# A change to a kernel

A Trainium2 kernel in raw Bass. Each change is traced through the code before it is run; then its result is given, and at the end why.

## The inputs

From the reference program:

~~~python
kernel_name = 'mk_dlrm_tower_d1_rec_r8_40f16d'
~~~

The reference program's inputs, by name, type and shape:

~~~text
r_dense_output: float32 [512, 128]
ids: int32 [512, 26]
tbl_0: float32 [1000, 128]
tbl_1: float32 [12500, 128]
tbl_2: float32 [1250, 128]
tbl_3: float32 [1000, 128]
tbl_4: float32 [125000, 128]
tbl_5: float32 [1250, 128]
tbl_6: float32 [12500, 128]
tbl_7: float32 [1000, 128]
tbl_8: float32 [1000, 128]
tbl_9: float32 [1250, 128]
tbl_10: float32 [1250, 128]
tbl_11: float32 [12500, 128]
tbl_12: float32 [1250, 128]
tbl_13: float32 [1000, 128]
tbl_14: float32 [12500, 128]
tbl_15: float32 [1250, 128]
tbl_16: float32 [1250, 128]
tbl_17: float32 [1000, 128]
tbl_18: float32 [12500, 128]
tbl_19: float32 [1000, 128]
tbl_20: float32 [1250, 128]
tbl_21: float32 [1250, 128]
tbl_22: float32 [12500, 128]
tbl_23: float32 [1250, 128]
tbl_24: float32 [12500, 128]
tbl_25: float32 [12500, 128]
W_top1: float32 [607, 512]
b_top1: float32 [512]
W_top2: float32 [512, 256]
b_top2: float32 [256]
W_top3: float32 [256, 1]
~~~

## The kernel

This version passes the check below.

~~~python
from contextlib import ExitStack
import concourse.bass as bass
from concourse import mybir
F32 = mybir.dt.float32
F32R = mybir.dt.float32r
BF16 = mybir.dt.bfloat16
I32 = mybir.dt.int32
ALU = mybir.AluOpType
ACT = mybir.ActivationFunctionType
P = 128
D = 128
BATCH = 512
TILES = BATCH // P
ROWS = [1000, 12500, 1250, 1000, 125000, 1250, 12500, 1000, 1000, 1250, 1250, 12500, 1250, 1000, 12500, 1250, 1250,
        1000, 12500, 1000, 1250, 1250, 12500, 1250, 12500, 12500]
TABLES = len(ROWS)
SLOTS = 32
USED = TABLES + 1
H1, H2 = 512, 256
HOT_FROM = [(0, 0), (3, 0), (7, 0), (8, 0), (13, 0), (17, 0), (19, 0), (2, 0)]
ONEHOT = [f for f, _ in HOT_FROM]
FROM = [t * P for _, t in HOT_FROM]
NHOT = len(ONEHOT)
FULL = FROM.count(0)
ORDER = ONEHOT + [f for f in range(TABLES) if f not in ONEHOT]
HOT_IN = [sum(first <= t for _, first in HOT_FROM) for t in range(TILES)]
TP = 125
DEPTH = [ROWS[f] // TP for f in ONEHOT]
DEPTHS = (8, 10)
MAXDEPTH = max(DEPTHS)
PARTS = [[(0, d // 2), (d // 2, d)] if j == 0 else [(0, d)] for j, d in enumerate(DEPTH)]
PARTS_BEFORE = [sum(len(p) for p in PARTS[:j]) for j in range(NHOT + 1)]
BY_SCALAR = [2 if j % 3 == 1 else 1 for j in range(NHOT)]
SCALAR_BEFORE = [sum(BY_SCALAR[:j]) for j in range(NHOT + 1)]
HOT_BEFORE = [sum(DEPTH[:j]) - SCALAR_BEFORE[j] for j in range(NHOT + 1)]
SLOT_FEATURE = [0] + [1 + f for f in ORDER]
QUAD = 4
ROW_UNITS = [[range(q, min(q + QUAD, TABLES)) for q in range(HOT_IN[t], TABLES, QUAD)] for t in range(TILES)]
GROUPS = P // QUAD
CHUNK = 8
CHUNKS = GROUPS // CHUNK
PITCH = 128
GCOLS = USED - 1
GROWS = (QUAD - 1) * SLOTS + USED
PAIRS = USED * (USED - 1) // 2
KT = 3
KP = PAIRS // KT
GRAM_BANK_TILE = TILES - 2
WARM_UP = 11
RAW_RING, SPLIT_RING, IDS_RING, HOT_RING, X_RING = 3, 2, 3, 6, 4
HOT_S_RING = SPLIT_RING * max(BY_SCALAR)
def packed_blocks():
    half, b = 14, 7
    blocks = [((g0, 1, ng), (f0, 0, nf)) for g0, ng, f0, nf in
              [(half, USED - half, 0, half), (b, b, 0, b), (3 * b, USED - 3 * b, half, b)]]
    for r in range(1, b):
        m = sum(1 for i in range(4) if i * b + r < USED)
        blocks.append(((r, b, m), (0, b, r)))
    return blocks
def packed_pairs():
    return [(g0 + i * gs, f0 + i * fs + j)
            for (g0, gs, ng), (f0, fs, nf) in packed_blocks() for i in range(ng) for j in range(nf)]
def schedule():
    rows = [[("rows", t, u) for u in range(len(ROW_UNITS[t]))] for t in range(TILES)]
    gram = [[("gram", t, c) for c in range(CHUNKS)] for t in range(TILES)]
    early = rows[0] + rows[1]
    steps = [("hot", 0, 0)]
    for j in range(1, FULL):
        steps += [("hot", j, 0)] + early[j - 1:j] * (j < FULL - 2)
    steps += early[FULL - 3:FULL]
    late = [("hot", j, 0) for j in range(FULL, NHOT)]
    for step in (late, gram[0][0:2], early[FULL:FULL + 1], gram[0][2:3], early[FULL + 1:], gram[0][3:4], "turn 0",
                 gram[1], "pairs 0", "turn 1", "l1 0", "pairs 1", "l2 0", rows[2][:-1], "l3 0", rows[2][-1:], "l1 1",
                 gram[2], "turn 2", "l2 1", rows[3][:3], "pairs 2", rows[3][3:], "l3 1",
                 gram[3], "turn 3", "l1 2", "pairs 3", "l1 3", "l2 2", "l2 3", "l3 2", "l3 3"):
        if isinstance(step, str):
            kind, t = step.split()
            step = [(kind, int(t), 0)]
        steps += step
    return steps
STEPS = schedule()
X_UNITS = [s for s in STEPS if s[0] in ("hot", "rows", "pairs")]
X_INDEX = {s: n for n, s in enumerate(X_UNITS)}
def banks():
    at, n = [], 0
    for kind, _, _ in STEPS:
        if kind == "gram":
            n = 0
        elif kind in ("hot", "rows", "pairs"):
            at.append(n % X_RING)
            n += 1
    return at
X_BANK = banks()
BY_VECTOR = [s[0] == "pairs" or (s[0] == "rows" and n > X_INDEX[("hot", NHOT - 1, 0)] + 1 and s[2] % 2 == 1)
             for n, s in enumerate(X_UNITS)]
def copies(n, by_vector):
    return BY_VECTOR[:n].count(by_vector)
def in_gram_bank(before):
    chunks = [n for n, s in enumerate(s for s in STEPS if s[0] == "gram") if s in STEPS[:before] and n % 2 == 0]
    return chunks[-1] + 1 if chunks else 0
def units_for(t, c):
    before = STEPS[:STEPS.index(("gram", t, c))]
    return 1 + max([n for n, s in enumerate(X_UNITS) if s in before and
                    (c == 0 and (s[0] == "hot" and FROM[s[1]] <= t * P or s[:2] == ("rows", t)) or c % 2 == 0 and X_BANK[n] >= 2)] or [-1])
def build(nc, gather_ids, hot_ids, consts, tables, dense_t, w_dense, w_dense2, w_pairs, b1, w2, b2, w3, out):
    with ExitStack() as ctx:
        def sb(name, shape, dt=F32):
            return ctx.enter_context(nc.sbuf_tensor(name, shape, dt))
        def psum(name, shape, dt=F32):
            return ctx.enter_context(nc.psum_tensor(name, shape, dt))
        def sem(name):
            return ctx.enter_context(nc.semaphore(name))
        idx = sb("idx", [P, TILES, TABLES], I32)
        ident_s = sb("ident", [P, P])
        ident = ident_s[:]
        numbers = sb("numbers", [TP, 4 * MAXDEPTH])
        row_number, minus_row_number = [
            {d: numbers[:, (i + s) * MAXDEPTH:(i + s + 1) * MAXDEPTH] for i, d in enumerate(DEPTHS)} for s in (0, 2)]
        rows = sb("rows", [P, TILES, TABLES - HOT_IN[0], D])
        raw = sb("raw", [TP, RAW_RING, MAXDEPTH, D])
        hi = sb("hi", [TP, SPLIT_RING, MAXDEPTH, D], F32R)
        lo = sb("lo", [TP, SPLIT_RING, MAXDEPTH, D], F32R)
        ids_b = sb("ids_b", [TP, IDS_RING, BATCH], I32)
        hot = sb("hot", [TP, HOT_RING, BATCH], F32R)
        hot_s = sb("hot_s", [TP, HOT_S_RING, BATCH], F32R)
        distance = sb("distance", [TP, BATCH])
        zeros = sb("zeros", [P, BATCH // 2])
        dense = sb("dense", [P, BATCH])
        x_t = sb("x_t", [P, BATCH, SLOTS])
        prod = sb("prod", [P, 2, GCOLS, GROUPS])
        PW = 4 * 7 * (SLOTS + 1)
        prod_b = sb("prod_b", [P, PW])
        packed = sb("packed", [P, 2, PAIRS])
        z_t = sb("z_t", [P, 2, KT, P])
        wd = sb("wd", [P, H1])
        wd2 = sb("wd2", [P, H1])
        wds = sb("wds", [P, H1])
        wp = sb("wp", [P, KT, H1])
        w2s = sb("w2s", [P, H1 // P, H2])
        w3s = sb("w3s", [P, H2 // P])
        b2s = sb("b2s", [P, H2 // P])
        h1 = sb("h1", [P, 2, H1])
        h2 = sb("h2", [P, 2, H2])
        y = sb("y", [1, BATCH])
        ps_g = [psum(f"ps_g{i}", [P, CHUNK, PITCH]) for i in range(2)]
        ps_x = [psum(f"ps_x{i}", [P, BATCH])[:] for i in range(2)]
        ps_x += [ps_g[0][:, i * (CHUNK // 2):(i + 1) * (CHUNK // 2), :].rearrange("p c n -> p (c n)") for i in range(2)]
        ps_l23 = psum("ps_l23", [P, 512])
        ps_l1 = psum("ps_l1", [P, H1])
        ps_l23 = [ps_x[2] if t == GRAM_BANK_TILE else ps_l23[:] for t in range(TILES)]
        idx_in = sem("idx_in")
        numbers_in = sem("numbers_in")
        ident_in = sem("ident_in")
        raw_in = [[sem(f"raw_in{r}_{i}") for i in range(max(len(p) for p in PARTS[r::RAW_RING]))] for r in range(RAW_RING)]
        ids_in = [sem(f"ids_in{i}") for i in range(IDS_RING)]
        dense_in = sem("dense_in")
        wd_in = sem("wd_in")
        wp_in = sem("wp_in")
        w2_in = sem("w2_in")
        rows_in = [[sem(f"rows_in{t}_{u}") for u in range(len(ROW_UNITS[t]))] for t in range(TILES)]
        pad_set = sem("pad_set")
        dense_set = sem("dense_set")
        ones_set = sem("ones_set")
        prod_set = sem("prod_set")
        wd_summed = sem("wd_summed")
        hi_ready = sem("hi_ready")
        lo_ready = sem("lo_ready")
        hot_ready = sem("hot_ready")
        hot_used = sem("hot_used")
        hot_s_ready = sem("hot_s_ready")
        distance_ready = sem("distance_ready")
        zeros_set = sem("zeros_set")
        x_ready = sem("x_ready")
        x_copied = {False: sem("x_copied_by_scalar"), True: sem("x_copied_by_vector")}
        gram_ready = sem("gram_ready")
        gram_copied = sem("gram_copied")
        turned = sem("turned")
        pairs_packed = sem("pairs_packed")
        l1_ready = sem("l1_ready")
        h1_ready = sem("h1_ready")
        l2_ready = sem("l2_ready")
        h2_ready = sem("h2_ready")
        l3_ready = sem("l3_ready")
        y_ready = sem("y_ready")
        out_done = sem("out_done")
        def x_places(unit):
            kind, a, u = unit
            bank = ps_x[X_BANK[X_INDEX[unit]]]
            if kind == "hot":
                return x_t[:, FROM[a]:, 1 + a], bank[:, FROM[a]:]
            g = ROW_UNITS[a][u]
            return (x_t[:, a * P:(a + 1) * P, 1 + g[0]:1 + g[-1] + 1],
                    bank[:, 0:len(g) * P].rearrange("d (s b) -> d b s", b=P))
        NBLOCKS = len(packed_blocks())
        block = ctx.enter_context(nc.Block())
        @block.sync
        def _(sp):
            sp.dma_start(idx[:], gather_ids).then_inc(idx_in, 16)
            def load_table(j):
                if j >= RAW_RING:
                    sp.wait_ge(lo_ready, PARTS_BEFORE[j - RAW_RING + 1])
                for i, (a, b) in enumerate(PARTS[j]):
                    sp.dma_start(raw[:, j % RAW_RING, a:b, :],
                                 tables[ONEHOT[j]].rearrange("(p k) d -> p k d", p=TP)[:, a:b, :]
                                 ).then_inc(raw_in[j % RAW_RING][i], 16)
            def load_ids(j):
                if j >= IDS_RING:
                    sp.wait_ge(hot_ready, HOT_BEFORE[j - IDS_RING + 1])
                    sp.wait_ge(hot_s_ready, SCALAR_BEFORE[j - IDS_RING + 1])
                sp.dma_start(ids_b[:, j % IDS_RING, :],
                             hot_ids[j:j + 1, :].to_broadcast([TP, BATCH])).then_inc(ids_in[j % IDS_RING], 16)
            load_ids(0)
            sp.dma_start(numbers[:], consts[0:TP, P:]).then_inc(numbers_in, 16)
            load_table(0)
            for j in range(1, NHOT):
                load_table(j)
                load_ids(j)
                if j == 1:
                    sp.dma_start(ident_s[:], consts[:, 0:P]).then_inc(ident_in, 16)
                    sp.dma_start(dense[:], dense_t).then_inc(dense_in, 16)
                if j == NHOT - 1:
                    sp.dma_start(wd[:], w_dense).then_inc(wd_in, 16)
                    sp.dma_start(wd2[:], w_dense2).then_inc(wd_in, 16)
                    sp.dma_start(wp[0:KP, :, :], w_pairs.rearrange("(k p) n -> p k n", p=KP)).then_inc(wp_in, 16)
                    sp.dma_start(wp[KP:KP + 1, KT - 1, :], b1).then_inc(wp_in, 16)
                    sp.dma_start(w2s[:], w2.rearrange("(k p) n -> p k n", p=P)).then_inc(w2_in, 16)
                    sp.dma_start(w3s[:], w3).then_inc(w2_in, 16)
                    sp.dma_start(b2s[:], b2).then_inc(w2_in, 16)
            sp.wait_ge(y_ready, TILES)
            sp.dma_start(out, y[:]).then_inc(out_done, 16)
            sp.wait_ge(out_done, 16)
        @block.gpsimd
        def _(pool):
            pool.wait_ge(idx_in, 16)
            for t in range(TILES):
                for u, unit in enumerate(ROW_UNITS[t]):
                    for g in unit:
                        pool.indirect_dma_start(rows[:, t, g - HOT_IN[0], :], None, tables[ORDER[g]],
                                                bass.IndirectOffsetOnAxis(idx[:, t, g:g + 1], 0)
                                                ).then_inc(rows_in[t][u], 16)
        @block.tensor
        def _(pe):
            def x_bank(unit):
                n = X_INDEX[unit]
                chunks = in_gram_bank(STEPS.index(unit))
                if X_BANK[n] >= 2 and chunks:
                    pe.wait_ge(gram_copied, QUAD * chunks)
                if X_BANK[n] in X_BANK[:n]:
                    m = max(m for m in range(n) if X_BANK[m] == X_BANK[n])
                    pe.wait_ge(x_copied[BY_VECTOR[m]], copies(m + 1, BY_VECTOR[m]))
                return ps_x[X_BANK[n]]
            def hot_rows(j):
                bank = x_bank(("hot", j, 0))
                for k in range(DEPTH[j]):
                    for i, (a, b) in enumerate(PARTS[j]):
                        if k == a:
                            pe.wait_ge(hi_ready, PARTS_BEFORE[j] + i + 1)
                            pe.wait_ge(lo_ready, PARTS_BEFORE[j] + i + 1)
                    n, ks = HOT_BEFORE[j] + k, k - (DEPTH[j] - BY_SCALAR[j])
                    if ks < 0:
                        pe.wait_ge(hot_ready, n + 1)
                        one_hot = hot[:, n % HOT_RING, :]
                    else:
                        pe.wait_ge(hot_s_ready, SCALAR_BEFORE[j] + ks + 1)
                        one_hot = hot_s[:, (SCALAR_BEFORE[j] + ks) % HOT_S_RING, :]
                    pe.matmul(bank[:, FROM[j]:], hi[:, j % SPLIT_RING, k, :], one_hot[:, FROM[j]:],
                              start=(k == 0), stop=False)
                    last = pe.matmul(bank[:, FROM[j]:], lo[:, j % SPLIT_RING, k, :], one_hot[:, FROM[j]:],
                                     start=False, stop=(k == DEPTH[j] - 1))
                    if ks < 0:
                        last.then_inc(hot_used, 1)
                last.then_inc(x_ready, 1)
            def gathered_rows(t, u):
                bank = x_bank(("rows", t, u))
                pe.wait_ge(ident_in, 16)
                pe.wait_ge(rows_in[t][u], 16 * len(ROW_UNITS[t][u]))
                for i, g in enumerate(ROW_UNITS[t][u]):
                    last = pe.transpose(bank[:, i * P:(i + 1) * P], rows[:, t, g - HOT_IN[0], :], ident)
                last.then_inc(x_ready, 1)
            def gram(t, c):
                units = units_for(t, c)
                for by_vector in (False, True):
                    if copies(units, by_vector):
                        pe.wait_ge(x_copied[by_vector], copies(units, by_vector))
                if t == 0 and c == 0:
                    pe.wait_ge(pad_set, 1)
                    pe.wait_ge(dense_set, 1)
                x = x_t[:, t * P:(t + 1) * P, :].rearrange("d (i q) s -> d i q s", q=QUAD)
                n = t * CHUNKS + c
                if n >= 2:
                    pe.wait_ge(gram_copied, QUAD * (n - 1))
                for i in range(CHUNK):
                    last = pe.matmul(ps_g[n % 2][0:GROWS, i, 0:QUAD * GCOLS],
                                     x[:, c * CHUNK + i, :, :].rearrange("d q s -> d (q s)")[:, 0:GROWS],
                                     x[:, c * CHUNK + i, :, 1:USED], start=True, stop=True)
                last.then_inc(gram_ready, 1)
            def turn_pairs(t):
                bank = x_bank(("pairs", t, 0))
                pe.wait_ge(pairs_packed, NBLOCKS * (t + 1))
                for k in range(KT):
                    last = pe.transpose(bank[0:KP, k * P:(k + 1) * P], packed[:, t % 2, k * KP:(k + 1) * KP], ident)
                last.then_inc(x_ready, 1)
            def layer1(t):
                if t == 0:
                    pe.wait_ge(wd_summed, 1)
                    pe.wait_ge(wp_in, 32)
                    pe.wait_ge(ones_set, 1)
                if t >= 1:
                    pe.wait_ge(h1_ready, t)
                for k in range(-1, KT):
                    if k == 0:
                        pe.wait_ge(x_copied[True], copies(X_INDEX[("pairs", t, 0)] + 1, True))
                    for n in range(H1 // P):
                        o, cols = ps_l1[:, n * P:(n + 1) * P], slice(n * P, (n + 1) * P)
                        if k < 0:
                            pe.matmul(o, wds[:, cols], dense[:, t * P:(t + 1) * P], start=(n == 0), stop=False,
                                      skip_group_check=True)
                        else:
                            kp = KP + (k == KT - 1)
                            last = pe.matmul(o, wp[0:kp, k, cols], z_t[0:kp, t % 2, k, :], start=False,
                                             stop=(k == KT - 1), skip_group_check=True)
                last.then_inc(l1_ready, 1)
            def layer2(t):
                if t == 0:
                    pe.wait_ge(w2_in, 48)
                elif t == GRAM_BANK_TILE:
                    pe.wait_ge(gram_copied, QUAD * (CHUNKS * TILES - 1))
                else:
                    pe.wait_ge(y_ready, t - 1 if t - 1 == GRAM_BANK_TILE else t)
                pe.wait_ge(h1_ready, t + 1)
                for n in range(H2 // P):
                    for k in range(H1 // P):
                        last = pe.matmul(ps_l23[t][:, n * P:(n + 1) * P], w2s[:, k, n * P:(n + 1) * P],
                                         h1[:, t % 2, k * P:(k + 1) * P], start=(k == 0), stop=(k == H1 // P - 1))
                last.then_inc(l2_ready, 1)
            def layer3(t):
                pe.wait_ge(h2_ready, (H2 // P) * (t + 1))
                for k in range(H2 // P):
                    last = pe.matmul(ps_l23[t][0:1, 384:384 + P], w3s[:, k:k + 1], h2[:, t % 2, k * P:(k + 1) * P],
                                     start=(k == 0), stop=(k == H2 // P - 1))
                last.then_inc(l3_ready, 1)
            pe.wait_ge(zeros_set, 1)
            for _ in range(WARM_UP):
                pe.matmul(ps_l1[:], zeros[:].bitcast(BF16)[:, 0:P], zeros[:].bitcast(BF16), start=True, stop=True)
            for kind, a, u in STEPS:
                if kind == "hot":
                    hot_rows(a)
                elif kind == "rows":
                    gathered_rows(a, u)
                elif kind == "gram":
                    gram(a, u)
                elif kind != "turn":
                    {"pairs": turn_pairs, "l1": layer1, "l2": layer2, "l3": layer3}[kind](a)
        @block.scalar
        def _(act):
            def high_part(j):
                if j >= SPLIT_RING:
                    act.wait_ge(x_ready, X_INDEX[("hot", j - SPLIT_RING, 0)] + 1)
                for i, (a, b) in enumerate(PARTS[j]):
                    act.wait_ge(raw_in[j % RAW_RING][i], 16 * len([m for m in range(j % RAW_RING, j + 1, RAW_RING)
                                                                     if i < len(PARTS[m])]))
                    act.activation(hi[:, j % SPLIT_RING, a:b, :], raw[:, j % RAW_RING, a:b, :],
                                   ACT.Copy).then_inc(hi_ready, 1)
            def one_hot(j):
                act.wait_ge(ids_in[j % IDS_RING], 16 * (j // IDS_RING + 1))
                if j == 0:
                    act.wait_ge(numbers_in, 16)
                for ks in range(BY_SCALAR[j]):
                    k = DEPTH[j] - BY_SCALAR[j] + ks
                    n = SCALAR_BEFORE[j] + ks
                    if n >= 1:
                        act.wait_ge(hot_s_ready, n)
                    act.activation(distance[:, FROM[j]:], ids_b[:, j % IDS_RING, FROM[j]:], ACT.Abs,
                                   bias=minus_row_number[DEPTH[j]][:, k:k + 1]).then_inc(distance_ready, 1)
                    act.wait_ge(distance_ready, n + 1)
                    act.activation(hot_s[:, n % HOT_S_RING, FROM[j]:], distance[:, FROM[j]:], ACT.Relu, bias=1.0,
                                   scale=-2.0).then_inc(hot_s_ready, 1)
            def copy_x(unit):
                n = X_INDEX[unit]
                if BY_VECTOR[n]:
                    return
                act.wait_ge(x_ready, n + 1)
                to, bank = x_places(unit)
                act.activation(to, bank, ACT.Copy).then_inc(x_copied[False], 1)
            def copy_gram(t, c):
                if t >= 2 and c == 0:
                    act.wait_ge(turned, t - 1)
                n = t * CHUNKS + c
                if n == 0:
                    act.wait_ge(prod_set, 1)
                act.wait_ge(gram_ready, n + 1)
                for q in range(QUAD):
                    p = slice(q * SLOTS, min((q + 1) * SLOTS, GROWS))
                    act.activation(prod[p, t % 2, :, c * CHUNK:(c + 1) * CHUNK].rearrange("p g i -> p i g"),
                                   ps_g[n % 2][p, :, q * GCOLS:(q + 1) * GCOLS], ACT.Copy).then_inc(gram_copied, 1)
            def relu1(t):
                act.wait_ge(l1_ready, t + 1)
                if t >= 2:
                    act.wait_ge(l2_ready, t - 1)
                act.activation(h1[:, t % 2, :], ps_l1[:], ACT.Relu).then_inc(h1_ready, 1)
            def relu2(t):
                act.wait_ge(l2_ready, t + 1)
                if t == 0:
                    act.wait_ge(w2_in, 48)
                if t >= 2:
                    act.wait_ge(l3_ready, t - 1)
                for n in range(H2 // P):
                    act.activation(h2[:, t % 2, n * P:(n + 1) * P], ps_l23[t][:, n * P:(n + 1) * P], ACT.Relu,
                                   bias=b2s[:, n:n + 1]).then_inc(h2_ready, 1)
            high_part(0)
            one_hot(0)
            high_part(1)
            one_hot(1)
            for step in STEPS:
                kind, a, u = step
                if kind in ("hot", "rows"):
                    copy_x(step)
                    if kind == "hot" and a + 2 < NHOT:
                        high_part(a + 2)
                        one_hot(a + 2)
                elif kind == "gram":
                    copy_gram(a, u)
                elif kind == "l1":
                    relu1(a)
                elif kind == "l2":
                    relu2(a)
        @block.vector
        def _(dve):
            def low_part(j, i):
                a, b = PARTS[j][i]
                dve.wait_ge(hi_ready, PARTS_BEFORE[j] + i + 1)
                dve.tensor_tensor(lo[:, j % SPLIT_RING, a:b, :], raw[:, j % RAW_RING, a:b, :],
                                  hi[:, j % SPLIT_RING, a:b, :].bitcast(F32), ALU.subtract).then_inc(lo_ready, 1)
            def one_hot(j, a, b):
                dve.wait_ge(ids_in[j % IDS_RING], 16 * (j // IDS_RING + 1))
                for k in range(a, b):
                    n = HOT_BEFORE[j] + k
                    if n >= HOT_RING:
                        dve.wait_ge(hot_used, n - HOT_RING + 1)
                    dve.tensor_scalar(hot[:, n % HOT_RING, FROM[j]:], ids_b[:, j % IDS_RING, FROM[j]:],
                                      row_number[DEPTH[j]][:, k:k + 1], None,
                                      ALU.is_equal).then_inc(hot_ready, 1)
            def turn_gram(t):
                dve.wait_ge(gram_copied, QUAD * CHUNKS * (t + 1))
                if t >= 1:
                    dve.wait_ge(pairs_packed, NBLOCKS * t)
                dve.transpose(prod_b[:, 0:GCOLS * SLOTS], prod[:, t % 2, :, :].rearrange("p g i -> p (g i)")
                              ).then_inc(turned, 1)
                dve.wait_ge(turned, t + 1)
                if t >= 2:
                    dve.wait_ge(x_ready, X_INDEX[("pairs", t - 2, 0)] + 1)
                at = 0
                for (g0, gs, ng), (f0, fs, nf) in packed_blocks():
                    step = gs * SLOTS + fs
                    first = (g0 - 1) * SLOTS + f0
                    base = first // step * step if step > SLOTS else first - first % SLOTS
                    v = prod_b[:, base:base + ng * step].rearrange("p (m s) -> p m s", s=step)
                    o = packed[:, t % 2, at:at + ng * nf].rearrange("p (m s) -> p m s", s=nf)
                    dve.tensor_copy(o, v[:, :, first - base:first - base + nf]).then_inc(pairs_packed, 1)
                    at += ng * nf
            def copy_z(t):
                n = X_INDEX[("pairs", t, 0)]
                dve.wait_ge(x_ready, n + 1)
                if t == 0:
                    dve.wait_ge(ones_set, 1)
                if t >= 2:
                    dve.wait_ge(l1_ready, t - 1)
                dve.tensor_copy(z_t[0:KP, t % 2, :, :],
                                ps_x[X_BANK[n]][0:KP, 0:KT * P].rearrange("p (k b) -> p k b", b=P)
                                ).then_inc(x_copied[True], 1)
            def copy_y(t):
                dve.wait_ge(l3_ready, t + 1)
                dve.tensor_copy(y[:, t * P:(t + 1) * P], ps_l23[t][0:1, 384:384 + P]).then_inc(y_ready, 1)
            def copy_x(unit):
                n = X_INDEX[unit]
                if not BY_VECTOR[n]:
                    return
                dve.wait_ge(x_ready, n + 1)
                to, bank = x_places(unit)
                dve.tensor_copy(to, bank).then_inc(x_copied[True], 1)
            dve.memset(zeros[:], 0.0).then_inc(zeros_set, 1)
            dve.memset(x_t[:, :, USED:SLOTS], 0.0).then_inc(pad_set, 1)
            dve.wait_ge(numbers_in, 16)
            one_hot(0, 0, 3)
            low_part(0, 0)
            one_hot(0, 3, 4)
            low_part(0, 1)
            one_hot(0, 4, DEPTH[0] - BY_SCALAR[0])
            for j in range(1, NHOT):
                low_part(j, 0)
                one_hot(j, 0, DEPTH[j] - BY_SCALAR[j])
            dve.wait_ge(dense_in, 16)
            dve.tensor_copy(x_t[:, :, 0].rearrange("d (t i q) -> d t i q", t=TILES, q=QUAD),
                            dense[:].rearrange("d (t q i) -> d t i q", t=TILES, q=QUAD)).then_inc(dense_set, 1)
            dve.memset(prod[96:P, :, :, :], 0.0).then_inc(prod_set, 1)
            dve.memset(z_t[96:P, :, KT - 1, :], 1.0).then_inc(ones_set, 1)
            dve.wait_ge(wd_in, 32)
            dve.tensor_tensor(wds[:], wd[:], wd2[:], ALU.add).then_inc(wd_summed, 1)
            for step in STEPS:
                kind, a, _ = step
                if kind in ("hot", "rows"):
                    copy_x(step)
                elif kind == "turn":
                    turn_gram(a)
                elif kind == "pairs":
                    copy_z(a)
                elif kind == "l3":
                    copy_y(a)
def kernel(**inputs):
    import numpy as np
    import concourse.bacc as bacc
    from concourse import mybir as mb
    from concourse.bass_utils import run_bass_kernel_spmd as run
    nc = bacc.Bacc("TRN2", target_bir_lowering=False, num_devices=1)
    ids = np.ascontiguousarray(inputs["ids"])
    w1 = np.ascontiguousarray(inputs["W_top1"])
    number = {}
    for f in range(USED):
        for g in range(f + 1, USED):
            number[f, g] = D + len(number)
    order = [number[tuple(sorted((SLOT_FEATURE[g], SLOT_FEATURE[f])))] for g, f in packed_pairs()]
    consts = np.zeros((P, P + 4 * MAXDEPTH), np.float32)
    consts[:, 0:P] = np.eye(P, dtype=np.float32)
    for i, depth in enumerate(DEPTHS):
        for p in range(TP):
            for k in range(depth):
                consts[p, P + i * MAXDEPTH + k] = p * depth + k
                consts[p, P + (i + 2) * MAXDEPTH + k] = -(p * depth + k)
    placed = ids.reshape(TILES, QUAD, GROUPS, TABLES).transpose(0, 2, 1, 3).reshape(BATCH, TABLES)
    data = {
        "gather_ids": placed[:, ORDER].reshape(TILES, P, TABLES).transpose(1, 0, 2),
        "hot_ids": placed[:, ONEHOT].T,
        "consts": consts,
        "dense_t": np.asarray(inputs["r_dense_output"]).T,
        "w_dense": w1[0:D],
        "w_dense2": w1[D + PAIRS:],
        "w_pairs": w1[order],
        "b1": np.asarray(inputs["b_top1"]).reshape(1, H1),
        "w2": inputs["W_top2"],
        "b2": np.asarray(inputs["b_top2"]).reshape(H2 // P, P).T,
        "w3": np.asarray(inputs["W_top3"]).reshape(H2 // P, P).T,
    }
    for f in range(TABLES):
        data[f"tbl_{f}"] = inputs[f"tbl_{f}"]
    arrays, ap = {}, {}
    for name, a in data.items():
        a = np.ascontiguousarray(a)
        arrays[f"in_{name}"] = a
        ap[name] = nc.dram_tensor(f"in_{name}", a.shape, mb.dt.from_np(a.dtype), kind="ExternalInput").ap()
    o = nc.dram_tensor("out_0", (1, BATCH), mb.dt.float32, kind="ExternalOutput").ap()
    build(nc, ap["gather_ids"], ap["hot_ids"], ap["consts"], [ap[f"tbl_{f}"] for f in range(TABLES)], ap["dense_t"],
          ap["w_dense"], ap["w_dense2"], ap["w_pairs"], ap["b1"], ap["w2"], ap["b2"], ap["w3"], o)
    r = run(nc, [arrays], core_ids=[0])
    return r.results[0]["out_0"].reshape(BATCH, 1)
~~~

## The check

Each version is built for the chip and then run in the instruction-level simulator with its race detector on. The run must end, and the outputs must be finite and agree with the reference within bounds. A version can fail by a data race, a semaphore race, a deadlock, NaN or inf, wrong values, a read of memory that it has not written, or a refusal by the build. The simulator fills memory that was never written with NaN and refuses most reads of bytes that still belong to an earlier tile. The race detector takes semaphore waits and drains, with what follows from them, as order. Queue order serves between TensorE's matmuls and transposes, except in the row-tile case below; on another engine it does not order a compute instruction's write after an earlier compute instruction's read, whatever the distance. It also counts as data races, when nothing orders them, two engines on one PSUM bank and 32-partition quadrant, reads included; two matmuls from different row tiles of one tiling mode into one bank and quadrant; and two Pool instructions in which different Q7 cores both read or both write the same 16 partitions, the cores being counted from each operand's start partition. A wait on an engine's compute instruction covers its earlier compute instructions. Most reads of SBUF or PSUM bytes last written under another tensor's name are refused, padding included.

## Change 1, to the kernel above

~~~diff
--- before.py
+++ after.py
@@ -36,6 +36,7 @@
 SLOT_FEATURE = [0] + [1 + f for f in ORDER]
 QUAD = 4
 ROW_UNITS = [[range(q, min(q + QUAD, TABLES)) for q in range(HOT_IN[t], TABLES, QUAD)] for t in range(TILES)]
+LAST_BY_VECTOR = 2
 GROUPS = P // QUAD
 CHUNK = 8
 CHUNKS = GROUPS // CHUNK
@@ -71,8 +72,8 @@
     late = [("hot", j, 0) for j in range(FULL, NHOT)]
     for step in (late, gram[0][0:2], early[FULL:FULL + 1], gram[0][2:3], early[FULL + 1:], gram[0][3:4], "turn 0",
                  gram[1], "pairs 0", "turn 1", "l1 0", "pairs 1", "l2 0", rows[2][:-1], "l3 0", rows[2][-1:], "l1 1",
-                 gram[2], "turn 2", "l2 1", rows[3][:3], "pairs 2", rows[3][3:], "l3 1",
-                 gram[3], "turn 3", "l1 2", "pairs 3", "l1 3", "l2 2", "l2 3", "l3 2", "l3 3"):
+                 gram[2], "turn 2", "l2 1", rows[3][:3], "pairs 2", rows[3][3:],
+                 gram[3], "turn 3", "l1 2", "pairs 3", "l3 1", "l1 3", "l2 2", "l2 3", "l3 2", "l3 3"):
         if isinstance(step, str):
             kind, t = step.split()
             step = [(kind, int(t), 0)]
@@ -82,19 +83,21 @@
 X_UNITS = [s for s in STEPS if s[0] in ("hot", "rows", "pairs")]
 X_INDEX = {s: n for n, s in enumerate(X_UNITS)}
 def banks():
-    at, n = [], 0
-    for kind, _, _ in STEPS:
+    at, run = [], 0
+    for kind, _, _ in STEPS + [("gram", TILES, 0)]:
         if kind == "gram":
-            n = 0
+            at += [(n - run + 2) % X_RING for n in range(run)]
+            run = 0
         elif kind in ("hot", "rows", "pairs"):
-            at.append(n % X_RING)
-            n += 1
+            run += 1
     return at
 X_BANK = banks()
 BY_VECTOR = [s[0] == "pairs" or (s[0] == "rows" and n > X_INDEX[("hot", NHOT - 1, 0)] + 1 and s[2] % 2 == 1)
              for n, s in enumerate(X_UNITS)]
 def copies(n, by_vector):
     return BY_VECTOR[:n].count(by_vector)
+def copied_by(chunks, by_vector):
+    return chunks // CHUNKS * LAST_BY_VECTOR if by_vector else chunks * QUAD - chunks // CHUNKS * LAST_BY_VECTOR
 def in_gram_bank(before):
     chunks = [n for n, s in enumerate(s for s in STEPS if s[0] == "gram") if s in STEPS[:before] and n % 2 == 0]
     return chunks[-1] + 1 if chunks else 0
@@ -148,6 +151,7 @@
         ps_l23 = psum("ps_l23", [P, 512])
         ps_l1 = psum("ps_l1", [P, H1])
         ps_l23 = [ps_x[2] if t == GRAM_BANK_TILE else ps_l23[:] for t in range(TILES)]
+        ps_l2 = [[ps_x[3] if t == TILES - 1 and n else ps_l23[t] for n in range(H2 // P)] for t in range(TILES)]
         idx_in = sem("idx_in")
         numbers_in = sem("numbers_in")
         ident_in = sem("ident_in")
@@ -173,7 +177,7 @@
         x_ready = sem("x_ready")
         x_copied = {False: sem("x_copied_by_scalar"), True: sem("x_copied_by_vector")}
         gram_ready = sem("gram_ready")
-        gram_copied = sem("gram_copied")
+        gram_copied = {False: sem("gram_copied_by_scalar"), True: sem("gram_copied_by_vector")}
         turned = sem("turned")
         pairs_packed = sem("pairs_packed")
         l1_ready = sem("l1_ready")
@@ -191,6 +195,11 @@
             g = ROW_UNITS[a][u]
             return (x_t[:, a * P:(a + 1) * P, 1 + g[0]:1 + g[-1] + 1],
                     bank[:, 0:len(g) * P].rearrange("d (s b) -> d b s", b=P))
+        def gram_places(n, q):
+            t, c = divmod(n, CHUNKS)
+            p = slice(q * SLOTS, min((q + 1) * SLOTS, GROWS))
+            return (prod[p, t % 2, :, c * CHUNK:(c + 1) * CHUNK].rearrange("p g i -> p i g"),
+                    ps_g[n % 2][p, :, q * GCOLS:(q + 1) * GCOLS])
         NBLOCKS = len(packed_blocks())
         block = ctx.enter_context(nc.Block())
         @block.sync
@@ -244,7 +253,7 @@
                 n = X_INDEX[unit]
                 chunks = in_gram_bank(STEPS.index(unit))
                 if X_BANK[n] >= 2 and chunks:
-                    pe.wait_ge(gram_copied, QUAD * chunks)
+                    pe.wait_ge(gram_copied[False], copied_by(chunks, False))
                 if X_BANK[n] in X_BANK[:n]:
                     m = max(m for m in range(n) if X_BANK[m] == X_BANK[n])
                     pe.wait_ge(x_copied[BY_VECTOR[m]], copies(m + 1, BY_VECTOR[m]))
@@ -288,7 +297,9 @@
                 x = x_t[:, t * P:(t + 1) * P, :].rearrange("d (i q) s -> d i q s", q=QUAD)
                 n = t * CHUNKS + c
                 if n >= 2:
-                    pe.wait_ge(gram_copied, QUAD * (n - 1))
+                    pe.wait_ge(gram_copied[False], copied_by(n - 1, False))
+                    if n % CHUNKS == 1:
+                        pe.wait_ge(gram_copied[True], copied_by(n - 1, True))
                 for i in range(CHUNK):
                     last = pe.matmul(ps_g[n % 2][0:GROWS, i, 0:QUAD * GCOLS],
                                      x[:, c * CHUNK + i, :, :].rearrange("d q s -> d (q s)")[:, 0:GROWS],
@@ -324,18 +335,18 @@
                 if t == 0:
                     pe.wait_ge(w2_in, 48)
                 elif t == GRAM_BANK_TILE:
-                    pe.wait_ge(gram_copied, QUAD * (CHUNKS * TILES - 1))
+                    pe.wait_ge(gram_copied[False], copied_by(CHUNKS * TILES - 1, False))
                 else:
                     pe.wait_ge(y_ready, t - 1 if t - 1 == GRAM_BANK_TILE else t)
                 pe.wait_ge(h1_ready, t + 1)
                 for n in range(H2 // P):
                     for k in range(H1 // P):
-                        last = pe.matmul(ps_l23[t][:, n * P:(n + 1) * P], w2s[:, k, n * P:(n + 1) * P],
+                        last = pe.matmul(ps_l2[t][n][:, n * P:(n + 1) * P], w2s[:, k, n * P:(n + 1) * P],
                                          h1[:, t % 2, k * P:(k + 1) * P], start=(k == 0), stop=(k == H1 // P - 1))
-                last.then_inc(l2_ready, 1)
+                    last.then_inc(l2_ready, 1)
             def layer3(t):
-                pe.wait_ge(h2_ready, (H2 // P) * (t + 1))
                 for k in range(H2 // P):
+                    pe.wait_ge(h2_ready, (H2 // P) * t + k + 1)
                     last = pe.matmul(ps_l23[t][0:1, 384:384 + P], w3s[:, k:k + 1], h2[:, t % 2, k * P:(k + 1) * P],
                                      start=(k == 0), stop=(k == H2 // P - 1))
                 last.then_inc(l3_ready, 1)
@@ -389,23 +400,22 @@
                 if n == 0:
                     act.wait_ge(prod_set, 1)
                 act.wait_ge(gram_ready, n + 1)
-                for q in range(QUAD):
-                    p = slice(q * SLOTS, min((q + 1) * SLOTS, GROWS))
-                    act.activation(prod[p, t % 2, :, c * CHUNK:(c + 1) * CHUNK].rearrange("p g i -> p i g"),
-                                   ps_g[n % 2][p, :, q * GCOLS:(q + 1) * GCOLS], ACT.Copy).then_inc(gram_copied, 1)
+                for q in range(QUAD - LAST_BY_VECTOR if c == CHUNKS - 1 else QUAD):
+                    to, block = gram_places(n, q)
+                    act.activation(to, block, ACT.Copy).then_inc(gram_copied[False], 1)
             def relu1(t):
                 act.wait_ge(l1_ready, t + 1)
                 if t >= 2:
-                    act.wait_ge(l2_ready, t - 1)
+                    act.wait_ge(l2_ready, (H2 // P) * (t - 1))
                 act.activation(h1[:, t % 2, :], ps_l1[:], ACT.Relu).then_inc(h1_ready, 1)
             def relu2(t):
-                act.wait_ge(l2_ready, t + 1)
                 if t == 0:
                     act.wait_ge(w2_in, 48)
                 if t >= 2:
                     act.wait_ge(l3_ready, t - 1)
                 for n in range(H2 // P):
-                    act.activation(h2[:, t % 2, n * P:(n + 1) * P], ps_l23[t][:, n * P:(n + 1) * P], ACT.Relu,
+                    act.wait_ge(l2_ready, (H2 // P) * t + (n + 1 if ps_l2[t][0] is not ps_l2[t][1] else H2 // P))
+                    act.activation(h2[:, t % 2, n * P:(n + 1) * P], ps_l2[t][n][:, n * P:(n + 1) * P], ACT.Relu,
                                    bias=b2s[:, n:n + 1]).then_inc(h2_ready, 1)
             high_part(0)
             one_hot(0)
@@ -441,7 +451,15 @@
                                       row_number[DEPTH[j]][:, k:k + 1], None,
                                       ALU.is_equal).then_inc(hot_ready, 1)
             def turn_gram(t):
-                dve.wait_ge(gram_copied, QUAD * CHUNKS * (t + 1))
+                n = CHUNKS * (t + 1)
+                dve.wait_ge(gram_ready, n)
+                if t == 0:
+                    dve.wait_ge(prod_set, 1)
+                for q in range(QUAD - LAST_BY_VECTOR, QUAD):
+                    to, block = gram_places(n - 1, q)
+                    dve.tensor_copy(to, block).then_inc(gram_copied[True], 1)
+                for by_vector in (False, True):
+                    dve.wait_ge(gram_copied[by_vector], copied_by(n, by_vector))
                 if t >= 1:
                     dve.wait_ge(pairs_packed, NBLOCKS * t)
                 dve.transpose(prod_b[:, 0:GCOLS * SLOTS], prod[:, t % 2, :, :].rearrange("p g i -> p (g i)")
~~~

### Trace

1. The diff in order.
 - `LAST_BY_VECTOR = 2` is a new constant.
 - `schedule()` moves `l3 1` from before `gram[3]` to after `pairs 3`.
 - `banks()` aligns each run of units so that its last one gets `ps_x[1]`.
 - `copied_by` splits the Gram copy count by engine.
 - `ps_l2` puts half n=1 of tile 3's second layer in `ps_x[3]`.
 - `gram_copied` becomes two semaphores, and `gram_places` is new.
 - `x_bank`, `gram` and `layer2` use the new counts.
 - `layer2` increments `l2_ready` twice per tile.
 - `layer3` waits on `h2_ready` per k.
 - Scalar `copy_gram` does q=0,1 of the last chunk, and `turn_gram` does q=2,3.
 - `relu1` and `relu2` use the new `l2_ready` counts.

2. Bank numbers. `FROM` is all zero, so FULL = 8 and each tile has 5 row units.
 - Run one has 16 units (8 hot, 8 rows) on banks 2,3,0,1,…, ending with unit 12 on 2, 13 on 3, 14 on 0 and 15 on 1.
 - Units 16 and 17 are runs of one, on bank 1.
 - Units 18 to 24 take 3,0,1,2,3,0,1, with pairs 0 = 18 and pairs 1 = 19.
 - Units 25 to 30 take 0,1,2,3,0,1, with pairs 2 = 28.
 - Pairs 3 = 31 takes bank 1.
 - The sentinel `("gram", TILES, 0)` flushes the last run, so `X_BANK` has 32 entries.

3. Do the grams overwrite uncopied units in `ps_g[0]` (`ps_x[2]`, `ps_x[3]`)? `units_for(0,0)` reaches unit 13, so 14 units are awaited. `units_for(2,0)` gives 25 and `units_for(3,0)` gives 31, which cover 22 and 28. Reuse by unit 18 waits for the copy of 13, unit 22 for vector count 3 (units 14, 16, 18), and unit 31 for the copy of 30. All are covered.

4. Gram copy counts. Scalar increments are 4,4,4,2 per tile. `copied_by(7,False)` = 28−2 = 26, and 4+4+4+2+4+4+4 = 26. Unit 27 waits for `copied_by(11,False)` = 40, which is chunks 0..10. `copied_by(15,False)` = 54 covers chunk 14. Vector chunks are 3,7,11,15, all in `ps_g[1]`, so uses of `ps_g[0]` need only the scalar count. Gram n=5 overwrites chunk 3 and waits for scalar 14 and vector 2; n=9 waits for vector 4 and n=13 for 6. The counts match.

5. Do the two engines collide on chunk 3? Scalar reads partitions 0..63. Vector reads 64..95 and 96..122 (GROWS = 123). The PSUM quadrants differ. The destination and source are both [p, 8, 26] fp32, legal for VectorE from PSUM to SBUF. The bytes of `prod` are disjoint by partition. The memset of `prod[96:P]` is closed by `dve.wait_ge(prod_set, 1)`. For tile 2 the slot's earlier transpose was awaited by `dve.wait_ge(turned, t + 1)` on the same engine. The local name `block` in `turn_gram` and `copy_gram` does not touch the outer one.

6. Can the new vector copies deadlock? Gram (1,1) needs `turn 0`, whose vector copies wait for `gram_ready` 4, already issued by the PE, and for `prod_set` 1, from VectorE's own earlier memset. Gram (2,1) needs `turn 1`, after `pairs 0` on VectorE; the PE issues pairs 0 before it. Tile 3 has the same form. The cycle does not form. The moved `l3 1` feeds `y_ready` 2 for `layer2(3)`, and `copy_y(1)` sits at the same step. `relu2(2)` waits for `l3_ready` 1 and `relu2(3)` for 2, both issued in time.

7. `l2_ready`. `relu1(2)` waits for 2 and `relu1(3)` for 4, the full layer 2 of tiles 0 and 1. `relu2` for t<3 waits for 2t+2, since `ps_l2[t][0] is ps_l2[t][1]`; for t=3 it waits for 7, then 8. Half n=1 of tile 3 lands in `ps_x[3]`, free since chunk 14 was awaited in `layer2(2)`. The main bank is free after `y_ready` 2. With t=3, scalar reads of n=0 and PE writes of n=1 are in different banks.

8. `layer3`. Before, it waited for `(H2 // P) * (t + 1)`, both halves of `relu2`. Now k=0 waits only for `h2_ready` 2t+1. The matmul writes `ps_l23[t][0:1, 384:384 + P]`. What else touches that bank? `relu2(t)` with n=1 reads `ps_l2[t][1][:, 128:256]`, on all partitions, quadrant 0 included.
 - t=3: n=1 is in `ps_x[3]` and the write is in the main bank. At `h2_ready` 7 the main-bank read is over. Different banks.
 - t=0: both are in the main `ps_l23` bank. k=0 waits for `h2_ready` 1, only the first activation. The second may still be reading while the PE writes row 0. The columns differ, but the Trainium skill's PSUM page says collisions go by bank and quadrant, whatever the columns.

9. Does another wait order the t=0 pair? Between `l2 0` and `l3 0` the PE runs units 20..23. Unit 20 awaits the scalar copy of 17, 21 awaits scalar Gram count 26 and the copy of 12; 22 awaits Gram count 26 and vector copy 18; 23 awaits vector copy 19. The scalar work awaited all precedes `relu2(0)` in `STEPS`. The vector copies do not depend on `relu2(0)` either. Scalar's copy of 20 follows `relu2(0)`, but the PE awaits it only at unit 24, after `l3 0`. The k=1 wait for 2 comes after the k=0 matmul. Nothing orders the pair.

10. Other tiles. For t=1 the moved `l3 1` follows gram (3,0), which awaits scalar copies issued after `relu2(1)`, so it is ordered. For t=2, `l2 2`, `l2 3`, `l3 2` follow: `layer2(3)` awaits `h1_ready` 4 (relu1(3), before `relu2(2)`) and `y_ready` 2, so `h2_ready` 5 leaves `relu2(2)` n=1 unordered in `ps_x[2]`. This is the same fault.

11. Weighing. Values, counts, shapes and progress hold. The fault is the bank and quadrant shared by the k=0 matmul of `layer3(0)` and the second ReLU read, first met at tile 0 and again at tile 2. In time the ReLU may well be finished, but the check takes only waits and drains, with what follows from them, as order, so a data race report is expected.

Verdict before the run: it fails with a data race (chance of passing: 13 in 100).

### Result

The version failed with a data race.

~~~text
PsumBankConflict: PSUM bank conflict (core 0): PE WRITE(ps_l23) and the earlier Activation READ(ps_l23) both use PSUM bank 6, partitions 0-31, and nothing orders them: the earlier instruction is Activation instruction #78 and engine PE is only synchronized with Activation instructions through #77.
Prior Instruction I-1151 : ACT Activation wait:S[l2_ready]>=2 out=[dt.float32@h2_set+128:[[512, 128], [1, 128]]] in=[dt.float32@ps_l23_set+128:[[512, 128], [1, 128]], dt.float32@b2s_set+1:[[2, 128], [1, 1]], 1, 0] func=ActivationFunctionType.Relu  update:S[h2_ready]++1
Current Instruction I-767 :  PE Matmult wait:S[h2_ready]>=1 out=[dt.float32@ps_l23_set+384:[[512, 1], [1, 128]]] in=[dt.float32@h2_set:[[512, 128], [1, 128]], dt.float32@w3s_set:[[2, 128], [1, 1]]] start_tensor_calc=True stop_tensor_calc=False tile_size=(128, 32) tile_position=(0, 0) 
~~~

## Trying a fix

Step 8 found it: `layer3(0)`'s k=0 matmul, released at `h2_ready` 1, writes `ps_l23` (bank 6, partitions 0-31), while Activation #78, `relu2(0)`'s n=1 read, is known only through #77. Step 10 adds tile 2. Both need the full count; tile 3 does not.

~~~diff
--- before.py
+++ after.py
@@ -347,5 +347,5 @@
             def layer3(t):
                 for k in range(H2 // P):
-                    pe.wait_ge(h2_ready, (H2 // P) * t + k + 1)
+                    pe.wait_ge(h2_ready, (H2 // P) * t + (k + 1 if ps_l2[t][0] is not ps_l2[t][1] else H2 // P))
                     last = pe.matmul(ps_l23[t][0:1, 384:384 + P], w3s[:, k:k + 1], h2[:, t % 2, k * P:(k + 1) * P],
                                      start=(k == 0), stop=(k == H2 // P - 1))
~~~

Tiles 0, 1 and 2 now wait for 2, 4 and 6 before k=0, so both ReLU reads precede the write to their bank. Tile 3 keeps 7 and 8, its halves being in different banks. `relu2(t)` needs only `l2_ready` and earlier `l3_ready` increments, issued before `layer3(t)`, so no cycle forms. The remaining risk is a later fault in the new Gram or bank counts that this one hid; their recount holds. Chance of passing: 93 in 100.

The patched version passed the check.

The pass confirms that the full count orders tile 0's pair, and no later fault appeared in the simulator; the patched version was not run on a chip. It cures the fault and gives up the early k=0 start on tiles 0 and 2, keeping it on tile 3. On tile 1 the fuller wait adds nothing, since gram (3,0) already ordered that pair. Tile 2's part was not tested alone. The text before the run left out one wait of `relu2(0)`, `w2_in` 48; `layer2(0)` waits for the same count before it, so there is still no cycle.

## Why change 1 failed

The check's text gives the rule: two engines on one PSUM bank and 32-partition quadrant need an order, reads included, so disjoint columns do not help. Before the change, one wait for `(H2 // P) * (t + 1)` stood ahead of the k loop and put both ReLU reads before the first write.

A chip would be harmed when the two overlap. The Trainium skill's PSUM page reports that a TensorE write beside a ScalarE read of one bank and quadrant raises `PSUM_COLLISION` and mostly gives the reader wrong data (this kernel was not run on a chip).

The trace in hindsight. Steps 8 and 9 decided it, and both hold: step 8 found the shared bank and quadrant, and step 9 showed that the waits at units 20 to 23 cover only scalar work before `relu2(0)`. Recounted: banks 1, 2, 3, 0 for those units, scalar Gram count 26, and unit 24 awaiting unit 20 only after `l3 0`.

The first run settles the tile 0 pair. The tile 2 pair of step 10 follows from the code, but no message names it; the patched version removes it, since `layer3(2)` then waits for 6. The pass also supports steps 3 to 7 as far as the simulator goes: banks, split Gram counts and progress.

To carry over. When one wait for several reads of a PSUM bank is split into a wait per piece, check, tile by tile, whether a write that it releases shares a bank and quadrant with another engine's reads still pending, even where the columns differ, and whether another wait orders the two, as on tile 1.
